# A change to a kernel

A Trainium2 kernel in raw Bass. Each change is traced through the code before it is run; then its result is given, and at the end why.

## The inputs

From the reference program:

~~~python
kernel_name = 'mk_flamingo_gated_d4_seqx_r4_8a89f1'
~~~

The reference program's inputs, by name, type and shape:

~~~text
x: float32 [8, 256, 256]
ctx_768: float32 [8, 256, 192]
mask_BxS_bk0: bool [8, 256]
g_xattn: float32 [4]
g_ffn: float32 [4]
L0_xattn_Wv: float32 [128, 256]
L0_xattn_bv: float32 [128]
L0_xattn_Wt: float32 [128, 192]
L0_xattn_bt: float32 [128]
L0_ffn_router_w: float32 [8, 256]
L0_ffn_router_b: float32 [8]
L0_ffn_w1: float32 [8, 256, 1024]
L0_ffn_b1: float32 [8, 1024]
L0_ffn_w2: float32 [8, 1024, 256]
L0_ffn_b2: float32 [8, 256]
L0_ffn_gamma: float32 [256]
L0_ffn_beta: float32 [256]
L1_xattn_Wq: float32 [256, 256]
L1_xattn_Wkv: float32 [512, 192]
L1_ffn_Wg: float32 [8, 256]
L1_ffn_W1: float32 [8, 682, 256]
L1_ffn_W2: float32 [8, 682, 256]
L1_ffn_W3: float32 [8, 256, 682]
L2_xattn_w_q: float32 [256, 1024]
L2_xattn_w_k: float32 [192, 1024]
L2_xattn_w_v: float32 [192, 1024]
L2_xattn_w_o: float32 [1024, 256]
L2_xattn_b_o: float32 [256]
L2_ffn_gate_w: float32 [8, 256]
L2_ffn_gate_bias: float32 [8]
L2_ffn_w1: float32 [8, 256, 256]
L2_ffn_w3: float32 [8, 256, 256]
L2_ffn_w2: float32 [8, 256, 256]
L2_ffn_sw1: float32 [512, 256]
L2_ffn_sw3: float32 [512, 256]
L2_ffn_sw2: float32 [256, 512]
L3_xattn_Wq: float32 [256, 256]
L3_xattn_bq: float32 [256]
L3_xattn_Wk: float32 [192, 256]
L3_xattn_bk: float32 [256]
L3_xattn_Wv: float32 [192, 256]
L3_xattn_bv: float32 [256]
L3_xattn_Wo: float32 [256, 256]
L3_xattn_bo: float32 [256]
L3_ffn_g_info: float32 [12, 2, 256]
L3_ffn_W_qkv: float32 [256, 768]
L3_ffn_W_proj: float32 [256, 256]
L3_ffn_b_proj: float32 [256]
~~~

## The kernel

This version passes the check below. Parts that the changes do not touch are left out, as marked.

~~~python
import math
from collections import defaultdict
from contextlib import ExitStack
import concourse.bass as bass
from concourse import mybir
F32 = mybir.dt.float32
U8 = mybir.dt.uint8
I32 = mybir.dt.int32
F32R = mybir.dt.float32r
ALU = mybir.AluOpType
ACT = mybir.ActivationFunctionType
AXX = mybir.AxisListType.X
RMAX = bass.bass_isa.ReduceOp.max
P = 128
B, S, D = 8, 256, 256
T = S // P
NT = B * T
DC = D // P
# ... lines 19 to 23 left out
ROWS = 256
NBLK = NT * P // ROWS
# ... lines 26 to 28 left out
BLOCKS = 8 * XROWS // ROWS + 16
F1T = -(-F1 // P)
F2 = 256
NE = 8
# ... lines 33 to 43 left out
class Attn:
    def __init__(self, name, d, qscale):
# ... lines 46 to 52 left out
        self.jobs = [j % 7 for j in range(12)]
        self.fills = self.groups // 2
class Packed:
    def __init__(self, name, qscale, mask=False, bias=False, clip=False, proj=False, own=False):
# ... lines 57 to 73 left out
        self.total = {"ct": 16 * B * ctx, "cs": 2 * B * ctx, "xs": 2 * B, "ws": 6, "qs": 2 * B, "ks": 2 * B,
# ... lines 75 to 82 left out
L1X = Packed("l1x", 0.25, mask=True)
L2X = Attn("l2x", 64, 0.125)
L3X = Packed("l3x", 0.25, bias=True, clip=True, proj=True)
L3F = Packed("l3f", 0.25, proj=True, own=True)
class Mix:
    def __init__(self, name, f, ring, cuts, slots, shared):
        self.name, self.f, self.ring, self.cuts, self.slots, self.shared = name, f, ring, cuts, slots, shared
        self.ft = -(-f // P)
        self.up = expert_size(f) - self.ft * D
        self.parts = len(cuts)
        self.first = NBLK if shared else 0
        self.jobs = [tuple(range(shared))] * self.first + [(shared + k,) for k in range(NE + DYN)]
        self.sets = shared + NE + DYN
        self.tiles = [[(w, h) for w in job for h in range(self.ft)] for job in self.jobs]
        self.a0 = [sum(len(t) for t in self.tiles[:k]) for k in range(len(self.jobs) + 1)]
# ... lines 98 to 105 stand in the diff
        for q in range(4):
            self.total[f"gt{q}"] = 16 * 2 * NT // 4
        for q in range(4):
            self.total[f"xg{q}"] = 16 * len(range(q, NE + DYN, 4))
            self.total[f"ys{q}"] = 16 * len(range(q, NE + DYN, 4))
        for q in range(ring):
            for part in range(self.parts):
                self.total[f"w{q + ring * part}"] = 16 * len(range(q, self.sets, ring))
            self.total[f"wd{q}"] = 16 * len(range(q, self.sets, ring))
    def columns(self, part):
        return slice(0 if part == 0 else self.cuts[part - 1], self.cuts[part])
    def part_of(self, h):
        return next(k for k, c in enumerate(self.cuts) if min((h + 1) * 2 * DC * P, self.up) <= c)
    def loaded(self, w, part):
        q = f"w{w % self.ring + self.ring * part}"
        return q, self.base[q] + 16 * (w // self.ring + 1)
    def down_loaded(self, w):
        q = f"wd{w % self.ring}"
        return q, self.base[q] + 16 * (w // self.ring + 1)
# ... lines 125 to 158 left out
def build(nc, a, out, layers=8):
    ctx = ExitStack()
    with ctx:
# ... lines 162 to 168 left out
        bank = [ctx.enter_context(nc.psum_tensor(f"bank{k}", [P, 512], F32)) for k in range(8)]
# ... lines 170 to 193 left out
        EW = expert_size(F1)
# ... lines 195 to 221 left out
        def halves_of(hi, lo):
            parts = [t.rearrange("p (w c f) -> p w c f", w=3, c=DC) for t in (hi, lo)]
            return [[t[:, w, :, :] for t in parts] for w in range(3)]
# ... lines 225 to 227 left out
        ew = under("ew", [P, 2, EW])
        ewl = sb("ewl", [P, 2, EW], F32R)
        w2 = under("w2", [P, 2, EW])
        ewh = sb("ewh", [P, 2, EW], F32R)
        n2q, n2k = DC * L2X.groups * P, L2X.kt * L2X.groups * P
        n2v, n2o = L2X.kt * L2X.width, L2X.width // P * D
        wq["l2x"] = w2[:, 0, 0:n2q].rearrange("p (c f) -> p c f", c=DC)
        wk["l2x"] = w2[0:L2X.kdim, 0, n2q:n2q + n2k].rearrange("p (c f) -> p c f", c=L2X.kt)
        wv["l2x"] = w2[0:L2X.kdim, 1, 0:n2v].rearrange("p (c f) -> p c f", c=L2X.kt)
        wo["l2x"] = w2[:, 1, n2v:n2v + n2o].rearrange("p (c f) -> p c f", c=L2X.width // P)
        w01 = ew[:, 0, 0:DC * F0 // 2 * 2].rearrange("p (c f) -> p c f", c=DC)
        w02 = ew[:, 1, 0:F0 // P * D].rearrange("p (c f) -> p c f", c=F0 // P)
        def set_of(e, s, w):
            flat = e[:, :, :].rearrange("p u w -> p (u w)")
            o = w % s.ring * expert_size(s.f)
            return flat[:, o:o + expert_size(s.f)]
        def weights(e, s, w, part):
            return set_of(e, s, w)[:, s.columns(part)]
# ... lines 246 to 253 stand in the diff
        arena = under("arena", [P, ARENA])
        split = sb("split", [P, ARENA], F32R)
        xn = sb("xn", [P, T, D])
        xt = sb("xt", [P, DC, S])
        ct = sb("ct", [CK, 2, S])
        bst = sb("bst", [P, T, 6]); mv = sb("mv", [P, T, 2]); rstd = sb("rstd", [P, T])
        o = [0]
        def cut(n):
            o[0] += n
            return arena[:, o[0] - n:o[0]]
        q8 = cut(8 * S).rearrange("p (g s) -> p g s", g=8)
        qT = q8
        kT = cut(8 * S).rearrange("p (g s) -> p g s", g=8)
        v = cut(T * NH * 64).rearrange("p (t n) -> p t n", t=T)
        prob = [cut(512) for _ in range(3)]
        probT = [cut(512) for _ in range(8)]
        oTs = cut(8 * S).rearrange("p (g s) -> p g s", g=8)
        on = [sb(f"on{t}", [P, D]) for t in range(T)]
        xt2 = arena[:, ARENA - DC * S:ARENA].rearrange("p (c s) -> p c s", c=DC)
        xtb = [xt, xt2]
        guided = 1200
        sq = [arena[:, guided + k * 512:guided + (k + 1) * 512] for k in range(2)]
        gprod = arena[:, guided + 1024:guided + 1536]
        ssq, ssg, inv, inv2 = (arena[:, guided + 2048 + k * NT * NH:guided + 2048 + (k + 1) * NT * NH] for k in range(4))
        hid0 = arena[:, 0:F0 // P * S].rearrange("p (c s) -> p c s", s=S)
        class Room:
            pass
        rooms = {}
        for s in (L1F, L2F):
            r = rooms[s.name] = Room()
            o[0] = 0
# ... lines 285 to 292 stand in the diff
            assert o[0] <= ARENA, (o[0], ARENA)
            r.back = arena[:, 0:2 * NT * D].rearrange("p (t d) -> p t d", d=D)
        assert o[0] <= ARENA, (o[0], ARENA)
        scr = sb("scr", [P, NT * NE * NE])
        sil = [sb(f"sil{k}", [P, ROWS]) for k in range(4)]
        tmp = scr[:, 0:D]
        z = scr[:, D:2 * D]
        nmax = sb("nmax", [P, NH + 1, T])
        esum = sb("esum", [P, NH, T])
        rec = sb("rec", [P, NH])
        recs = sb("recs", [P, T, NH])
        idle = sb("idle", [P, 3])
        pidle = sb("pidle", [P, 1])
        norms = sb("norms", [P, 2 * T])
        diag = probT[0][:, 0:T * P].rearrange("p (t q) -> p t q", t=T)
# ... lines 308 to 321 left out
        tri = sb("tri", [P, NE, NE])
        sim = sb("sim", [P, NT]); regm = sb("regm", [P, NT]); ss = sb("ss", [P, 4 * NH])
        qk4 = sb("qk4", [P, NT, 4])
        qp, kp = qk4[:, :, 0:2], qk4[:, :, 2:4]
        mrow = sb("mrow", [P, 2, S])
        bm = sb("bm", [P, NH]); rsel = sb("rsel", [P, P]); wcol = sb("wcol", [P, 1])
        def xnb(b, t):
            return xn[:, t, :] if b == 0 else on[t][:, :]
        names = ("x_in", "w0_in", "w0f_in", "att_in", "consts", "tanh", "phase", "out_done", "w3_in", "w2a_in", "w2b_in",
                 "xn", "xnT", "xt", "rq", "rd", "zero")
        g = {n: sem(n) for n in names}
        def group(p, *ns):
            return {n: sem(f"{p}_{n}") for n in ns}
        ph = {"l2x": group("l2x", "ct", "q", "k", "v", "qc", "kc", "vc", "s", "mx", "e", "pT", "pTc", "pv", "oc", "dve",
                           "y", "yr", "pn", "psum")}
# ... lines 337 to 344 stand in the diff
        for s in (L1X, L3X, L3F):
            ph[s.name] = pk
        for s, then in ((L1X, L3X), (L3X, L3F)):
            then.base.update((n, s.base[n] + s.total[n]) for n in s.total)
        table = nc.dram_tensor("rows_by_expert", (BLOCKS, ROWS, D), F32, kind="Internal").ap()
        block = ctx.enter_context(nc.Block())
        n_phase = {"l0x": 1, "l0f": 2, "l1x": 3, "l1f": 4, "l2x": 5, "l2f": 6, "l3x": 7, "sim": 8, "l3f": 9}
        order = [["l0x"], ["l0f"], ["l1x"], ["l1f"], ["l2x"], ["l2f"], ["l3x"], ["sim", "l3f"]]
        run = [n for l in order[:layers] for n in l]
        attn = {s.name: s for s in (L2X,)}
        packs = {s.name: s for s in (L1X, L3X, L3F)}
        asked, requests = {}, 0
        for n, one in (("l0x", 1 + B), ("l0f", 1 + B), ("l1x", B), ("l1f", 1), ("l2x", B), ("l2f", 1), ("l3x", B),
                       ("sim", 2)):
            asked[n] = requests
# ... lines 360 to 365 left out
        def entered(name, n):
            return n + (n_phase[name] - 1) * B
        @block.sync
        def _(sp):
# ... lines 370 to 382 left out
            def load_set(s, w, src, free_up=None, free_down=None):
# ... lines 384 to 394 left out
                for part in range(s.parts):
                    sp.dma_start(weights(ew, s, w, part), src[:, s.columns(part)]).then_inc(mo[s.loaded(w, part)[0]], 16)
                if free_down:
                    sp.wait_ge(mo["y"], free_down)
                sp.dma_start(set_of(ew, s, w)[:, s.up:], src[:, s.up:]).then_inc(mo[s.down_loaded(w)[0]], 16)
            def first_experts(s, src):
                sp.wait_ge(g["phase"], n_phase[s.name] - 1 - (1 if s.shared else 0))
                for w in range(s.ring):
                    load_set(s, w, src)
            def experts(s, src):
                m, r, at = mo, rooms[s.name], s.base
                def block(k):
                    e = k - s.first
                    if e < NE:
                        return slice(e * (XROWS // ROWS), e * (XROWS // ROWS) + 1)
                    return bass.ds(sp.value_load(dyni[0:1, 1, e - NE:e - NE + 1], min_val=0, max_val=BLOCKS - 1), 1)
                def rows_for(k):
# ... lines 412 to 416 left out
                    if e >= 4:
                        sp.wait_ge(m["tp"], at["tp"] + k - 3)
# ... lines 419 to 423 left out
                for k, job in enumerate(s.jobs):
                    e = k - s.first
                    if s.first <= k + 3 < len(s.jobs):
                        rows_for(k + 3)
                    if e >= -1:
                        for w in job:
                            if w + s.ring < s.sets:
                                load_set(s, w + s.ring, src, at["a"] + s.a0[k + 1], at["y"] + k + 1)
                    if e >= 0:
                        to = block(k)
                        sp.wait_ge(m["yo"], at["yo"] + k + 1)
                        sp.dma_start(table[to, :, :].rearrange("o (t p) d -> p (o t) d", p=P), r.y[e % 4])\
                            .then_inc(m[f"ys{e % 4}"], 16)
            def packing(s):
# ... lines 438 to 448 left out
                def rows_of(pack, hl, j, parts, done):
                    for slot, part in enumerate(parts):
                        r0 = 64 * j + 16 * slot
                        sp.dma_start(pack[r0:r0 + 16, :, :].bitcast(F32), hl[:, part, j, :].bitcast(F32)).then_inc(done, 16)
# ... lines 453 to 508 left out
        def _(pool):
# ... lines 510 to 539 left out
            for e in range(NE):
                for row, value in enumerate((e * XROWS, e * (XROWS // ROWS) + 1)):
                    nc.gpsimd.memset(ebase[:, row, e:e + 1], float(value)).then_inc(g["consts"], 1)
                    done[0] += 1
            for e in range(16):
                for row, value in enumerate((e, NE * XROWS // ROWS + e, e * ROWS)):
# ... lines 546 to 573 left out
            def split_packed(s):
                at = s.base["ws"]
                for w, r in enumerate((P, s.kdim, s.kdim)):
                    high = w16[s.name][w][0]
                    nc.gpsimd.tensor_copy(high[0:r, :, :], raw[s.name][0:r, w, :, :]).then_inc(pk["ws"], 1)
                pool.wait_ge(pk["ws"], at + 3)
                for w, r in enumerate((P, s.kdim, s.kdim)):
                    high, low = w16[s.name][w]
                    nc.gpsimd.tensor_tensor(low[0:r, :, :], raw[s.name][0:r, w, :, :], high[0:r, :, :], ALU.subtract)\
                        .then_inc(pk["ws"], 1)
            def packing(s):
# ... lines 585 to 598 left out
                def parts(dst, src, done, k):
                    nc.gpsimd.tensor_copy(dst[:, 0, :, :], src).then_inc(m[done], 1)
                    pool.wait_ge(m[done], at[done] + 2 * k + 1)
                    nc.gpsimd.tensor_tensor(dst[:, 1, :, :], src, dst[:, 0, :, :], ALU.subtract).then_inc(m[done], 1)
# ... lines 603 to 608 left out
                def context(n):
# ... lines 610 to 612 left out
                    parts(cT16, ct[:, :, :], "cs", n)
                def with_bias(n):
                    pool.wait_ge(g["xn"], entered(s.name, n) * T + T)
# ... lines 616 to 630 left out
                for n in range(-3, B + 1):
# ... lines 632 to 634 left out
                    for h in range(NH):
                        if s.clip and 0 <= n < B and by_pool(h + 1) > by_pool(h):
                            clamp(n, h)
                        if h == 4 and ahead:
                            filled("xT", n + 3)
                            parts(xT16, xt[:, :, :], "xs", n + 3)
                        if h == 9 and ahead:
                            filled("q", n + 3)
                            if n + 3 > 0:
                                pool.wait_ge(m["pq"], at["pq"] + s.loads * (n + 3))
                            parts(qhl, qf[:, :, :], "qs", n + 3)
                        if h == 10 and n + 4 < B and not s.own:
                            root({"asked": asked[s.name]}, n + 5, rstd[:, :], rstd[:, :], mhalf[:, 0:T])
                        if h == 12 and ahead:
                            filled("k", n + 3)
                            if n + 3 > 0:
                                pool.wait_ge(m["pk"], at["pk"] + s.loads * (n + 3))
                            parts(khl, kf[:, :, :], "ks", n + 3)
                        if h == 13 and s.proj and n + 4 < B:
# ... lines 654 to 674 stand in the diff
                    for w in range(2):
# ... lines 676 to 683 stand in the diff
                    split_packed(L3F)
                if not s.shared:
                    for sem_, jobs, pairs in (("w2b_in", 22, later2[2:4]), ("w2a_in", 23, later2[0:2])):
                        pool.wait_ge(m["a"], at["a"] + s.a0[jobs])
                        for dst, src in pairs:
                            pool.dma_start(dst, src).then_inc(g[sem_], 16)
                for q in range(4):
                    pool.wait_ge(m[f"ys{q}"], at[f"ys{q}"] + s.total[f"ys{q}"])
                for t in range(NT):
                    for w in range(2):
                        nc.gpsimd.indirect_dma_start(
                            r.back[:, 2 * t + w, :], None, all_rows,
                            bass.IndirectOffsetOnAxis(ap=sli[:, w, t:t + 1], axis=0)).then_inc(m[f"gt{t // 4}"], 16)
                if not s.shared:
                    for dst, src in later:
# ... lines 699 to 738 left out
        def _(dve):
# ... lines 740 to 767 left out
            def normalise(n, b):
                for t in range(T):
                    r = bass.ds(n * T + t, 1)
                    ts(xnb(b, t), x[:, n * T + t, :], mva[:, r, 0], rstda[:, r],
                       ALU.subtract, ALU.mult).then_inc(g["xn"], 1)
# ... lines 773 to 802 left out
            def feed_forward():
# ... lines 804 to 806 left out
                def step(n, b, first, last):
# ... lines 808 to 817 left out
                    for t in range(T):
                        ch.link(ts(zs[t], zs[t], mv[:, t, 0:1], rstd[:, t:t + 1], ALU.subtract, ALU.mult))
# ... lines 820 to 824 left out
            def attention(s, gi):
# ... lines 826 to 836 left out
                def front(n):
                    dve.wait_ge(g["rd"], m["asked"] + n + 1)
                    dve.wait_ge(g["xnT"], entries(s.name, n))
                    for t in range(T):
                        ts(xn[:, t, :], x[:, n * T + t, :], mv[:, t, 0:1], rstd[:, t:t + 1],
                           ALU.subtract, ALU.mult).then_inc(g["xn"], 1)
                def projected(n):
                    for j in range(s.qjobs):
                        dve.wait_ge(m["q"], n * s.qjobs + j + 1)
                        src = bank[s.jobs[j]][:, :].rearrange("p (k s) -> p k s", k=2)
# ... lines 847 to 887 left out
            def packing(s, gi):
# ... lines 889 to 906 left out
                def normal(n):
# ... lines 908 to 911 left out
                    for t in range(T):
                        r = n * T + t
                        mean, scale = (mva[:, r, 0:1], rstda[:, r:r + 1]) if s.own else (mv[:, t, 0:1], rstd[:, t:t + 1])
                        ts(xn[:, t, :], x[:, r, :], mean, scale, ALU.subtract, ALU.mult).then_inc(g["xn"], 1)
# ... lines 916 to 920 left out
                def maxima(n, c):
# ... lines 922 to 931 left out
                    for t in range(T):
                        ins = tt(nmhl[:, c, t, :, 1, :], nmf[:, c, t, :, :], nmhl[:, c, t, :, 0, :], ALU.subtract)
# ... lines 934 to 1036 left out
            def mixture(s, gi):
# ... lines 1038 to 1040 left out
                for t in range(NT):
                    ts(r.all[:, t, :], x[:, t, :], mva[:, t, 0:1], rstda[:, t:t + 1], ALU.subtract, ALU.mult)\
                        .then_inc(g["xn"], 1)
# ... lines 1044 to 1048 left out
                ch.link(tt(sel[:, :, :], lg[:, :, :], gmv.broadcast_to(full), ALU.subtract))
# ... lines 1050 to 1071 left out
                ch.link(tt(second[:, :, :], lg[:, :, :], larger[:, :, :], ALU.subtract))
# ... lines 1073 to 1081 left out
                part = [scr[:, w * NT * NE:(w + 1) * NT * NE].rearrange("p (t e) -> p t e", e=NE) for w in range(3)]
# ... lines 1083 to 1089 left out
                ch.link(tt(part[2], bank[1][:, 0:NT * NE].rearrange("p (t e) -> p t e", e=NE),
                           ebase[:, 0:1, :].broadcast_to(full), ALU.add))
                ch.link(tt(part[2][:, 1:NT, :], part[2][:, 1:NT, :], upto[0][:, 0:NT - 1, :], ALU.add))
                for w in range(2):
                    ins = tt(part[w], part[2], both[w][:, :, :], ALU.mult)
                ch.link(ins)
                for w in range(2):
                    ins = V.tensor_reduce(slf[:, w, :], part[w], AXX, ALU.add)
                ch.link(ins)
                ch.link(V.tensor_copy(sli[:, :, :], slf[:, :, :]))
                V.memset(idle[:, 0:1], 0.0).then_inc(m["sl"], 1)
# ... lines 1101 to 1111 left out
                ch.link(V.tensor_reduce(start, p3[0][:, 0:NE, :], AXX, ALU.add))
                ch.link(tt(end, start, extra, ALU.add))
                ch.link(tt(value, ebase[:, 1, :], start, ALU.subtract))
                ch.link(tt(p3[0], e3(end, 16), d3(dbase[:, 0, :], 16), ALU.is_le))
                ch.link(tt(p3[1], e3(start, 16), d3(dbase[:, 0, :], 16), ALU.is_le))
                ch.link(tt(p3[1], p3[1], p3[0], ALU.subtract))
                ch.link(tt(p3[2], e3(value, 16), d3(dbase[:, 0, :], 16), ALU.add))
                ch.link(tt(p3[2], p3[2], p3[1], ALU.mult))
                ch.link(V.tensor_reduce(dynf[:, 0, :], p3[0], AXX, ALU.add))
                ch.link(V.tensor_reduce(dynf[:, 1, :], p3[2], AXX, ALU.add))
                ch.link(stt(unused, dynf[:, 0, :], NE - 0.5, dbase[:, 1, :], ALU.is_gt, ALU.mult))
                ch.link(tt(dynf[:, 1, :], dynf[:, 1, :], unused, ALU.add))
                ch.link(ts(dynf[:, 0, :], dynf[:, 0, :], NE - 1.0, None, ALU.min))
                ch.link(V.tensor_copy(dyni[:, :, :], dynf[:, :, :]))
                V.memset(idle[:, 0:1], 0.0).then_inc(m["dy"], 1)
# ... lines 1127 to 1136 stand in the diff
                    c0 = ROWS if rr.start == 0 else 0
                    if n >= s.slots:
                        dve.wait_ge(m["y"], at["y"] + s.job_of[n - s.slots] + 1)
# ... lines 1140 to 1153 stand in the diff
                        dve.wait_ge(m["y"], at["y"] + k + 1)
                        rows = x[:, 2 * k:2 * k + 2, :]
                        stt(rows, bank[4 + k % 2][:, :].rearrange("p (t d) -> p t d", t=2), tgf[:, gi:gi + 1], rows,
                            ALU.mult, ALU.add).then_inc(m["yo"], 1)
                for t in range(NT):
                    if t % 4 == 0:
                        dve.wait_ge(m[f"gt{t // 4}"], at[f"gt{t // 4}"] + 16 * 8)
                    for w in range(2):
                        ch.link(stt(x[:, t, :], r.back[:, 2 * t + w, :], gw[:, w, t:t + 1], x[:, t, :], ALU.mult, ALU.add))
                s.total["dve"] = ch.k
                if not s.shared:
                    L2F.base["dve"] = at["dve"] + ch.k
                V.memset(idle[:, 0:1], 0.0).then_inc(g["phase"], 1)
            def guide():
                ch = Chain(dve, sm["dve"])
# ... lines 1169 to 1243 left out
        def _(act):
            A = nc.scalar.activation
            def copy(dst, src):
                return A(dst, src, ACT.Copy)
            def turned(name, n, b=0, first_bank=6):
                act.wait_ge(g["xnT"], entries(name, n) + 1)
                copy(xtb[b][:, :, :], bank[first_bank + b][:, :].rearrange("p (c s) -> p c s", c=DC))\
                    .then_inc(g["xt"], 1)
# ... lines 1252 to 1271 left out
            def attention(s):
                m = ph[s.name]
                def front(n):
                    act.wait_ge(g["xnT"], entries(s.name, n) + 1)
                    copy(xt[:, :, :], bank[7][:, :].rearrange("p (c s) -> p c s", c=DC)).then_inc(g["xt"], 1)
                def projected(n):
                    for j in range(s.qjobs):
                        act.wait_ge(m["k"], n * s.qjobs + j + 1)
                        copy(kT[:, 2 * j:2 * j + 2, :],
                             bank[s.jobs[s.qjobs + j]][:, :].rearrange("p (k s) -> p k s", k=2)).then_inc(m["kc"], 1)
                    for j in range(s.vjobs):
                        act.wait_ge(m["v"], n * s.vjobs + j + 1)
                        copy(v[:, j // 2, (j % 2) * 512:(j % 2 + 1) * 512], bank[s.jobs[2 * s.qjobs + j]][:, :])\
                            .then_inc(m["vc"], 1)
                def gathered(n, f):
                    act.wait_ge(m["pv"], n * s.groups + 2 * f + 2)
                    copy(oTs[:, 2 * f:2 * f + 2, :], bank[5 + f % 2][:, :].rearrange("p (k s) -> p k s", k=2))\
# ... lines 1289 to 1314 left out
            def packing(s):
# ... lines 1316 to 1322 left out
                def turned(n):
# ... lines 1324 to 1326 left out
                    copy(xt[:, :, :], halves(src)).then_inc(done, 1)
                def projected(what, n, dst, used, bias):
# ... lines 1329 to 1334 left out
                    else:
                        ins = copy(dst[:, :, :], halves(src))
                    ins.then_inc(done, 1)
                def values(n):
                    src, done = made("v", n)
                    copy(v16[n % 4][:, :, :].rearrange("p t (h e) -> p t h e", h=NH)[:, :, :, 0:16],
                         src[:, :].rearrange("p (t h e) -> p t h e", t=T, h=NH)).then_inc(done, 1)
                def maxima(n, c):
# ... lines 1343 to 1345 left out
                    copy(nmT[c][:, :], src[0:16, 0:S]).then_inc(done, 1)
                def gathered(n, f):
# ... lines 1348 to 1350 left out
                    copy(oT16[:, 2 * f:2 * f + 2, :], halves(bank[4])).then_inc(m["oc"], 1)
# ... lines 1352 to 1363 left out
                def register_turned(n):
# ... lines 1365 to 1367 left out
                    copy(pXT[:, :, :], src[:, 0:T * NX].rearrange("p (t q) -> p t q", t=T)).then_inc(done, 1)
                def outputs_turned(n):
# ... lines 1370 to 1372 left out
                    copy(onT[:, :, :], src[:, :].rearrange("p (k q) -> p k q", k=T * DC)).then_inc(done, 1)
                def registers(n):
# ... lines 1375 to 1379 left out
                    for j in range(2):
                        to = qx[64 * j:64 * j + 48, :].rearrange("p (r c) -> p r c", c=NX + 2)[:, :, 0:NX]
                        copy(to.rearrange("p r (g k) -> p r g k", k=NH)[:, :, :, j],
                             qpack[n % 3][64 * j:64 * j + 48, :, 0:NREG]).then_inc(m["rx"], 1)
                if s.own:
                    act.wait_ge(m["mr"], 1)
                    copy(mrow[:, :, :].rearrange("p k s -> p (k s)"), bank[4][:, :]).then_inc(m["mc"], 1)
# ... lines 1387 to 1405 left out
                        if h == 10 and 0 <= n < B:
                            gathered(n, 0)
                        if h == 10 and 0 <= n + 1 < B:
                            maxima(n + 1, 0)
                        if h == 12 and ahead:
                            projected("k", n + 3, kf, "ks", bk3)
                        if h == 13 and s.proj and 0 <= n - 1 < B:
                            outputs_turned(n - 1)
                        if h == 14 and s.own and 0 <= n + 1 < B:
                            registers(n + 1)
            def mixture(s):
                m, r, at = mo, rooms[s.name], s.base
                for n in range(B):
                    if n >= 2:
                        act.wait_ge(m["lg"], at["lg"] + n - 1)
# ... lines 1421 to 1429 stand in the diff
                    act.wait_ge(m["a"], at["a"] + n + 1)
                    if n >= 4:
                        act.wait_ge(m["hid"], at["hid"] + n - 3)
                    A(sil[n % 4][rr, :], bank[n % 4][0:rr.stop - rr.start, 0:ROWS], ACT.Silu).then_inc(m["sil"], 1)
                def results(k):
                    e = k - s.first
                    act.wait_ge(m["y"], at["y"] + k + 1)
# ... lines 1437 to 1450 stand in the diff
                        results(k)
            def guide():
                turned("sim", 0)
                def step(n, b, first, last):
                    if not last:
                        turned("sim", n + 1, 1 - b)
                    act.wait_ge(sm["prod"], n + 1)
                    if not first:
                        act.wait_ge(sm["qc"], n + 1)
                    A(sq[b], bank[b][:, :], ACT.Square).then_inc(sm["sq"], 1)
                steps(act, step)
                act.wait_ge(sm["sums"], 1)
                A(inv, ssq, ACT.Sqrt).then_inc(sm["sqrt"], 1)
            act.wait_ge(g["w0_in"], 16 * 6)
            A(tgx[:, :], gates_x[:, :], ACT.Tanh).then_inc(g["tanh"], 1)
# ... lines 1466 to 1468 left out
            act.dma_start(table.rearrange("b s d -> (b s) d").rearrange("(p k) d -> p k d", p=P),
                          mrow[:, 0:1, :].broadcast_to([P, BLOCKS * ROWS // P, D])).then_inc(g["zero"], 16)
# ... lines 1471 to 1483 left out
        def _(pe):
            mm, tr = nc.tensor.matmul, nc.tensor.transpose
            def mm3(out_, ab, cd, start, stop):
                (ah, al), (bh, bl) = ab, cd
                mm(out_, al, bh, start=start, stop=False)
                mm(out_, ah, bl, start=False, stop=False)
                return mm(out_, ah, bh, start=False, stop=stop)
            def turn(name, n, b=0, first_bank=6):
                pe.wait_ge(g["xn"], entered(name, n) * T + T)
# ... lines 1493 to 1497 left out
            def similarity():
                turn("l0x", 0)
                def rows(n):
                    pe.wait_ge(l0x["dg"], n + 1)
                    for t in range(T):
                        ins = mm(bank[5][:, t * P:(t + 1) * P], ones[:, :], diag[:, t, :], start=True, stop=True)
                    ins.then_inc(l0x["rows"], 1)
                def step(n, b, first, last):
                    if not last:
                        if not first:
                            pe.wait_ge(g["xt"], n)
                        turn("l0x", n + 1, 1 - b)
                    pe.wait_ge(g["xt"], n + 1)
                    pe.wait_ge(l0x["ct"], n * 16 + 16)
                    for c in range(DC):
                        mm(bank[0][:, 0:S], w0v[:, c, :], xtb[b][:, c, :], start=c == 0, stop=c == DC - 1)
                    for c in range(2):
                        ins = mm(bank[1][:, 0:S], w0t[:, c, :], ct[:, c, :], start=c == 0, stop=c == 1)
# ... lines 1516 to 1520 left out
                    for t in range(T):
                        mm(bank[2 + b][:, t * S:(t + 1) * S], qT[:, 0, t * P:(t + 1) * P], qT[:, 1, :],
                           start=True, stop=True)
                    for k in range(2):
                        for t in range(T):
                            c = k * T + t
                            ins = mm(bank[4][:, c:c + 1], kT[:, k, t * P:(t + 1) * P], ones[:, 0:1], start=True, stop=True)
# ... lines 1528 to 1530 left out
            def feed_forward():
                nj = F0 // P
                turn("l0f", 0, 0, 4)
                def step(n, b, first, last):
                    pe.wait_ge(g["xt"], entries("l0f", n) + 1)
                    for j in range(nj):
                        if j >= 4:
                            pe.wait_ge(l0f["hc"], n * nj + j - 3)
                        for c in range(DC):
                            ins = mm(bank[j % 4][:, 0:S], w01[:, c, j * P:(j + 1) * P], xtb[b][:, c, :],
# ... lines 1541 to 1547 left out
                    for t in range(T):
                        for j in range(nj):
                            ins = mm(bank[6 + t][:, 0:D], hid0[:, j, t * P:(t + 1) * P], w02[:, j, :],
# ... lines 1551 to 1553 left out
            def attention(s):
                m = ph[s.name]
                w_q, w_k, w_v = wq[s.name], wk[s.name], wv[s.name]
                def front(n):
                    pe.wait_ge(g["xn"], entered(s.name, n) * T + T)
                    for t in range(T):
                        for c in range(DC):
                            ins = tr(bank[7][:, c * S + t * P:c * S + (t + 1) * P], xn[:, t, c * P:(c + 1) * P],
                                     ident[:, :])
                    ins.then_inc(g["xnT"], 1)
                def project(n):
                    pe.wait_ge(g["xt"], entries(s.name, n) + 1)
                    pe.wait_ge(m["ct"], n * 16 + 16)
                    for w, what, kt_, of, mk in ((w_q, "q", DC, xt, 0), (w_k, "k", s.kt, ct, 1)):
                        for j in range(s.qjobs):
# ... lines 1569 to 1571 left out
                            for k in range(2):
                                gr = 2 * j + k
                                dst = bank[s.jobs[job]][:, k * S:(k + 1) * S]
                                for c in range(kt_):
                                    ins = mm(dst, w[:, c, gr * P:(gr + 1) * P], of[:, c, :], start=c == 0, stop=c == kt_ - 1)
# ... lines 1577 to 1579 left out
                    for j in range(s.vjobs):
# ... lines 1581 to 1586 left out
                        for c in range(s.kt):
                            ins = mm(bank[s.jobs[job]][:, :], ct[:, c, t * P:(t + 1) * P], w_v[:, c, c0:c0 + 512],
                                     start=c == 0, stop=c == s.kt - 1)
                        ins.then_inc(m["v"], 1)
                def scores(n, h):
# ... lines 1592 to 1595 left out
                    for t in range(T):
                        ins = mm(bank[h % 3][:, t * S:(t + 1) * S], qT[r0:r0 + 64, gr, t * P:(t + 1) * P],
# ... lines 1598 to 1611 left out
                def values(n, gr):
# ... lines 1613 to 1617 left out
                    for kt in range(T):
                        for j in range(s.per):
                            h = gr * s.per + j
                            r0 = j * s.rows
                            ins = mm(bank[5 + gr // 2 % 2][r0:r0 + s.d, gr % 2 * S:(gr % 2 + 1) * S],
# ... lines 1623 to 1644 left out
                def finish(n):
                    pe.wait_ge(m["oc"], (n + 1) * s.fills)
                    for t in range(T):
                        for c in range(s.groups):
                            ins = mm(bank[7][:, t * S:(t + 1) * S], oTs[:, c, t * P:(t + 1) * P],
# ... lines 1650 to 1664 left out
            def packing(s):
# ... lines 1666 to 1676 left out
                def turned(n):
                    pe.wait_ge(g["xn"], entered(s.name, n) * T + T)
                    to, done = room("xT", n)
                    for t in range(T):
                        for c in range(DC):
                            ins = tr(to[:, c * S + t * P:c * S + (t + 1) * P], xn[:, t, c * P:(c + 1) * P], ident[:, :])
                    ins.then_inc(done, 1)
                def across(what, n, j, w, of, r):
# ... lines 1685 to 1688 left out
                    for c in range(DC):
                        ins = mm3(to[:, j * S:(j + 1) * S], [t[0:r, c, j * P:(j + 1) * P] for t in w],
# ... lines 1691 to 1700 left out
                def values_of(n, t):
# ... lines 1702 to 1705 left out
                    for c in range(DC):
                        ins = mm3(to[:, t * D:(t + 1) * D], [keyed[:, u, c, t * P:(t + 1) * P] for u in range(2)],
# ... lines 1708 to 1717 left out
                def heads_of(n, h):
                    i = n * NH + h
                    if 0 <= n + 1 < B:
# ... lines 1721 to 1728 left out
                        for t in range(T):
                            ins = mm(bank[h % 2][:, t * S:(t + 1) * S], q[rows, r, t * P:(t + 1) * P], k[rows, r, :],
                                     start=True, stop=True)
                        ins.then_inc(m["s"], 1)
                    if 0 <= n < B:
# ... lines 1734 to 1742 left out
                        for t in range(T):
                            ins = mm(bank[2 + h % 2][:, t * S:(t + 1) * S], k[rows, r, t * P:(t + 1) * P], q[rows, r, :],
                                     start=True, stop=True)
                        ins.then_inc(m["st"], 1)
                def values(n, gr):
# ... lines 1748 to 1759 left out
                    for kt in range(T):
                        for j in range(4):
                            h = gr * 4 + j
                            ins = mm(bank[4][j * 32:j * 32 + s.vs, gr % 2 * S:(gr % 2 + 1) * S],
# ... lines 1764 to 1781 left out
                def finish(n):
                    filled("w", n)
                    to, done = room("y", n)
                    for t in range(T):
                        for c in range(DC):
                            ins = mm(to[:, t * D:(t + 1) * D], onT[:, t * DC + c, :], wo[s.name][:, c, :],
                                     start=c == 0, stop=c == DC - 1)
                    ins.then_inc(done, 1)
                def register_scores(n):
                    pe.wait_ge(m["rx"], at["rx"] + 2 * n + 2)
                    to, done = room("rs", n)
                    for r in range(8):
                        ins = mm(to[0:NX, 0:S], qx[:, r * NX:(r + 1) * NX], kpack[n % 3][:, r, :], start=r == 0, stop=r == 7)
# ... lines 1795 to 1801 left out
                def register_values(n):
                    filled("rt", n)
                    to, done = room("ro", n)
                    for t in range(T):
                        ins = mm(to[0:NX, 0:NH * s.vs], pXT[:, t, :], v16[n % 4][:, t, :], start=t == 0, stop=t == T - 1)
                    ins.then_inc(done, 1)
                def registers(n):
                    filled("ro", n)
                    to, done = room("rg", n)
                    mm(to[:, 0:D], rsel[0:NX, :], onx[0:NX, :], start=True, stop=True).then_inc(done, 1)
                pe.wait_ge(g["phase"], n_phase[s.name] - 1)
                pe.wait_ge(m["ws"], at["ws"] + 6)
                if s.bias:
                    pe.wait_ge(m["bv"], 1)
                    for c in range(DC):
                        ins = mm(bank[4][:, 0:D], scr[:, c * P:(c + 1) * P], wo[s.name][:, c, :], start=c == 0, stop=c == DC - 1)
                    ins.then_inc(m["bp"], 1)
                if s.own:
                    for i in range(NT):
                        r0, c0 = 32 * (i % 4), i // 4 * P
                        ins = mm(bank[4][r0:r0 + 4, c0:c0 + P], qk4[:, i, :], ident[:, :], start=True, stop=True)
# ... lines 1823 to 1860 left out
            def mixture(s, wg):
                m, r, at = mo, rooms[s.name], s.base
                name = s.name
                def logits(n):
                    pe.wait_ge(g["xt"], entries(name, n) + 1)
                    for t in range(T):
                        for c in range(DC):
                            ins = mm(bank[0][:, (n * T + t) * NE:(n * T + t + 1) * NE], xtb[n % 2][:, c, t * P:(t + 1) * P],
                                     wg[:, c, :], start=c == 0, stop=c == DC - 1)
                    ins.then_inc(m["lg"], 1)
                for n in range(B):
                    pe.wait_ge(g["xn"], entered(name, n) * T + T)
                    if n >= 2:
                        pe.wait_ge(g["xt"], entries(name, n) - 1)
                    for t in range(T):
                        for c in range(DC):
                            ins = tr(bank[6 + n % 2][:, c * S + t * P:c * S + (t + 1) * P],
                                     r.all[:, n * T + t, c * P:(c + 1) * P], ident[:, :])
                    ins.then_inc(g["xnT"], 1)
                    if n > 0:
                        logits(n - 1)
                logits(B - 1)
                pe.wait_ge(m["mk"], at["mk"] + 1)
                mm(bank[1][:, 0:NT * NE], strict[:, :], lg[:, :, :].rearrange("p t e -> p (t e)"), start=True, stop=True)
                mm(bank[1][:, NT * NE:2 * NT * NE], ones[:, :], lg[:, :, :].rearrange("p t e -> p (t e)"), start=True, stop=True)\
                    .then_inc(m["rk"], 1)
                def turned(k):
                    if k < s.first:
                        src = r.all[:, 2 * k:2 * k + 2, :]
                    else:
                        q, n = s.rows_in(k)
# ... lines 1892 to 1898 stand in the diff
                        for t in range(2):
                            ins = tr(bank[6 + k % 2][:, c * ROWS + t * P:c * ROWS + (t + 1) * P],
                                     src[:, t, c * P:(c + 1) * P], ident[:, :])
                    ins.then_inc(m["tp"], 1)
# ... lines 1903 to 1917 stand in the diff
                        q, n = s.down_loaded(w)
                        pe.wait_ge(m[q], n)
                    pe.wait_ge(m["hid"], at["hid"] + s.a0[k + 1])
                    if k >= 2:
                        pe.wait_ge(m["yo"], at["yo"] + k - 1)
                    for q in range(2):
                        for n, (w, h) in enumerate(s.tiles[k]):
                            rr = hidden_rows(s.f, h)
                            ins = mm(bank[4 + k % 2][:, q * D:(q + 1) * D],
# ... lines 1927 to 1932 stand in the diff
                for k in range(len(s.jobs)):
                    for i in range(1, len(s.tiles[k])):
                        up(k, i)
                    if k + 2 < len(s.jobs):
                        turned(k + 2)
                    if k + 1 < len(s.jobs):
                        up(k + 1, 0)
                    down(k)
            def guide():
                turn("sim", 0)
                def step(n, b, first, last):
                    if not last:
                        pe.wait_ge(g["xt"], entries("sim", n))
                        turn("sim", n + 1, 1 - b)
                    pe.wait_ge(g["xt"], entries("sim", n) + 1)
                    if not first:
                        pe.wait_ge(sm["qc"], n)
                    for t in range(T):
                        for c in range(DC):
                            ins = mm(bank[b][:, t * D:(t + 1) * D], xtb[b][:, c, t * P:(t + 1) * P], wqs[:, c, :],
# ... lines 1953 to 1974 left out
def kernel(**inputs):
# ... lines 1976 to 1984 left out
    def per_expert(w1, w2, w3):
        f = w1.shape[0]
        full, end, half = f // P * P, f % P, P // 2
        down = np.zeros((-(-f // P) * P, D), w1.dtype)
        down[0:full] = w3.T[0:full]
        parts = [rows(w[h:h + P].T, DC) for h in range(0, full, P) for w in (w1, w2)]
        if end:
            ends = np.zeros((P, D), w1.dtype)
            ends[0:end], ends[half:half + end] = w1[full:], w2[full:]
            down[full + half:full + half + end] = w3.T[full:]
            parts.append(rows(ends.T, DC))
        return np.concatenate([p.reshape(P, -1) for p in parts + [rows(down, -(-f // P))]], axis=1)
# ... lines 1997 to 2037 left out
~~~

## The check

Each version is built for the chip and then run in the instruction-level simulator with its race detector on. The run must end, and the outputs must be finite and agree with the reference within bounds. A version can fail by a data race, a semaphore race, a deadlock, NaN or inf, wrong values, a read of memory that it has not written, or a refusal by the build. The simulator fills memory that was never written with NaN and refuses most reads of bytes that still belong to an earlier tile.

## Change 1, to the kernel above

~~~diff
--- before.py
+++ after.py
@@ -98,8 +98,7 @@
         self.job_of = [k for k, t in enumerate(self.tiles) for _ in t]
         self.base = defaultdict(int)
         self.total = {"lg": B, "gd": 1, "ga": 1, "rk": 1, "mk": 1, "sl": 1, "dy": 1, "sc": 16 * 2 * NT,
-                      "wh": self.parts * self.sets, "ws": self.parts * self.sets,
-                      "tp": len(self.jobs), "xh": len(self.jobs), "xl": len(self.jobs), "y": len(self.jobs),
+                      "tp": len(self.jobs), "xh": len(self.jobs), "y": len(self.jobs),
                       "yo": len(self.jobs)}
         for n in ("a", "sil", "hid"):
             self.total[n] = self.a0[-1]
@@ -246,8 +245,7 @@
         def expert_up(s, w, h, c):
             whole = (h + 1) * P <= s.f
             o = (h * 2 * DC + c) * P
-            return [[set_of(e, s, w)[:, o + k * DC * P:o + k * DC * P + P] for e in (ewh, ewl)]
-                    for k in range(2 if whole else 1)]
+            return [set_of(ew, s, w)[:, o + k * DC * P:o + k * DC * P + P] for k in range(2 if whole else 1)]
         def expert_down(s, w):
             return set_of(ew, s, w)[:, s.up:].rearrange("p (h d) -> p h d", d=D)
         ARENA = 16 * S + T * NH * 64 + (3 + 8) * 512 + 8 * S
@@ -285,8 +283,7 @@
             r.all = cut(NT * D).rearrange("p (t d) -> p t d", d=D)
             r.hid = [cut(ROWS) for _ in range(s.slots)]
             n = o[0]
-            r.xt = [[split[:, n + k * 1024 + w * 512:n + k * 1024 + w * 512 + 512].rearrange("p (c s) -> p c s", c=DC)
-                     for w in range(2)] for k in range(2)]
+            r.xt = [arena[:, n + k * 512:n + k * 512 + 512].rearrange("p (c s) -> p c s", c=DC) for k in range(2)]
             o[0] += 2048
             r.rows = [cut(2 * D).rearrange("p (t d) -> p t d", d=D) for _ in range(4)]
             r.y = [cut(2 * D).rearrange("p (t d) -> p t d", d=D) for _ in range(4)]
@@ -337,8 +334,8 @@
         l0x = group("l0x", "fin", "ct", "vt", "vtc", "dots", "dg", "rows", "dve")
         l0f = group("l0f", "yc", "h", "hc", "y", "dve")
         mo = group("mo", "lg", "gd", "ga", "rk", "mk", "sl", "dy", "sc", "gt0", "gt1", "gt2", "gt3",
-                   "w0", "w1", "w2", "w3", "w4", "wd0", "wd1", "wd2", "wd3", "wd4", "wh", "ws", "xg0", "xg1", "xg2", "xg3",
-                   "ys0", "ys1", "ys2", "ys3", "tp", "xh", "xl", "a", "sil", "hid", "y", "yo", "dve")
+                   "w0", "w1", "w2", "w3", "w4", "wd0", "wd1", "wd2", "wd3", "wd4", "xg0", "xg1", "xg2", "xg3",
+                   "ys0", "ys1", "ys2", "ys3", "tp", "xh", "a", "sil", "hid", "y", "yo", "dve")
         L2F.base.update(L1F.total)
         sm = group("sim", "q", "sq", "qc", "prod", "sums", "sqrt", "dve", "pool")
         pk = group("pk", *L1X.total, "dve", "mr", "mc", "qi", "bv", "bp")
@@ -654,21 +651,9 @@
                             with_bias(n + 4)
             def mixture(s):
                 m, r, at = mo, rooms[s.name], s.base
-                def split_set(w):
-                    for part in range(s.parts):
-                        q, n = s.loaded(w, part)
-                        k = w * s.parts + part
-                        whole, low, high = (weights(t, s, w, part) for t in (ew, ewl, ewh))
-                        pool.wait_ge(m[q], n)
-                        nc.gpsimd.tensor_copy(high, whole).then_inc(m["wh"], 1)
-                        pool.wait_ge(m["wh"], at["wh"] + k + 1)
-                        nc.gpsimd.tensor_tensor(low, whole, high, ALU.subtract).then_inc(m["ws"], 1)
                 all_rows = table.rearrange("b s d -> (b s) d")
                 pool.wait_ge(g["phase"], n_phase[s.name] - 1)
                 root({"asked": asked[s.name]}, 1, rstda[:, :], rstda[:, :], mhalf[:, 0:NT])
-                pool.wait_ge(g["xn"], entered(s.name, 0) * T + NT)
-                for w in range(s.ring):
-                    split_set(w)
                 pool.wait_ge(g["zero"], 16)
                 pool.wait_ge(m["sl"], at["sl"] + 1)
                 for t in range(NT):
@@ -676,8 +661,6 @@
                         nc.gpsimd.indirect_dma_start(
                             all_rows, bass.IndirectOffsetOnAxis(ap=sli[:, w, t:t + 1], axis=0), r.all[:, t, :], None)\
                             .then_inc(m["sc"], 16)
-                for w in range(s.ring, s.sets):
-                    split_set(w)
                 if s.shared:
                     pool.wait_ge(g["w3_in"], 16 * 3)
                     split_packed(L3X)
@@ -1127,10 +1110,6 @@
                 for w in range(2):
                     ch.link(tt(part[w], sel[:, :, :], both[w][:, :, :], ALU.mult))
                     ch.link(V.tensor_reduce(gw[:, w, :], part[w], AXX, ALU.add))
-                def low_part(k):
-                    high, low = r.xt[k % 2]
-                    dve.wait_ge(m["xh"], at["xh"] + k + 1)
-                    tt(low, bank[6 + k % 2][:, :].rearrange("p (c s) -> p c s", c=DC), high, ALU.subtract).then_inc(m["xl"], 1)
                 def hidden(k, i):
                     n, h = s.a0[k] + i, s.tiles[k][i][1]
                     rr = hidden_rows(s.f, h)
@@ -1140,14 +1119,10 @@
                     dve.wait_ge(m["sil"], at["sil"] + n + 1)
                     tt(r.hid[n % s.slots][rr, :], sil[n % 4][rr, :], bank[n % 4][rr, c0:c0 + ROWS], ALU.mult)\
                         .then_inc(m["hid"], 1)
-                low_part(0)
-                low_part(1)
                 hidden(0, 0)
                 for k in range(len(s.jobs)):
                     for i in range(1, len(s.tiles[k])):
                         hidden(k, i)
-                    if k + 2 < len(s.jobs):
-                        low_part(k + 2)
                     if k + 1 < len(s.jobs):
                         hidden(k + 1, 0)
                     if k < s.first:
@@ -1421,9 +1396,9 @@
                     turned(s.name, n, n % 2)
                 act.wait_ge(m["gd"], at["gd"] + 1)
                 A(sel[:, :, :], sel[:, :, :], ACT.Exp).then_inc(m["ga"], 1)
-                def high_part(k):
+                def turned_rows(k):
                     act.wait_ge(m["tp"], at["tp"] + k + 1)
-                    copy(r.xt[k % 2][0], bank[6 + k % 2][:, :].rearrange("p (c s) -> p c s", c=DC)).then_inc(m["xh"], 1)
+                    copy(r.xt[k % 2], bank[6 + k % 2][:, :].rearrange("p (c s) -> p c s", c=DC)).then_inc(m["xh"], 1)
                 def silu(k, i):
                     n = s.a0[k] + i
                     rr = hidden_rows(s.f, s.tiles[k][i][1])
@@ -1437,14 +1412,14 @@
                     if e >= 4:
                         act.wait_ge(m[f"ys{e % 4}"], at[f"ys{e % 4}"] + 16 * (e // 4))
                     copy(r.y[e % 4], bank[4 + k % 2][:, :].rearrange("p (t d) -> p t d", d=D)).then_inc(m["yo"], 1)
-                high_part(0)
-                high_part(1)
+                turned_rows(0)
+                turned_rows(1)
                 silu(0, 0)
                 for k in range(len(s.jobs)):
                     for i in range(1, len(s.tiles[k])):
                         silu(k, i)
                     if k + 2 < len(s.jobs):
-                        high_part(k + 2)
+                        turned_rows(k + 2)
                     if k + 1 < len(s.jobs):
                         silu(k + 1, 0)
                     if k >= s.first:
@@ -1892,7 +1867,7 @@
                         pe.wait_ge(m[q], n)
                         src = r.rows[(k - s.first) % 4]
                     if k >= 2:
-                        pe.wait_ge(m["xl"], at["xl"] + k - 1)
+                        pe.wait_ge(m["xh"], at["xh"] + k - 1)
                     else:
                         pe.wait_ge(g["xt"], entries(name, B))
                     for c in range(DC):
@@ -1903,15 +1878,16 @@
                 def up(k, i):
                     w, h = s.tiles[k][i]
                     n = s.a0[k] + i
-                    pe.wait_ge(m["ws"], at["ws"] + w * s.parts + s.part_of(h) + 1)
+                    q, landed = s.loaded(w, s.part_of(h))
+                    pe.wait_ge(m[q], landed)
                     if i == 0:
-                        pe.wait_ge(m["xl"], at["xl"] + k + 1)
+                        pe.wait_ge(m["xh"], at["xh"] + k + 1)
                     if n >= 4:
                         pe.wait_ge(m["hid"], at["hid"] + n - 3)
                     for half in range(2 if hidden_rows(s.f, h).start == 0 else 1):
                         for c in range(DC):
-                            ins = mm3(bank[n % 4][:, half * ROWS:(half + 1) * ROWS], expert_up(s, w, h, c)[half],
-                                      [t[:, c, :] for t in r.xt[k % 2]], c == 0, c == DC - 1)
+                            ins = mm(bank[n % 4][:, half * ROWS:(half + 1) * ROWS], expert_up(s, w, h, c)[half],
+                                     r.xt[k % 2][:, c, :], start=c == 0, stop=c == DC - 1)
                     ins.then_inc(m["a"], 1)
                 def down(k):
                     for w in s.jobs[k]:
@@ -1927,6 +1903,7 @@
                                      r.hid[(s.a0[k] + n) % s.slots][rr, q * P:(q + 1) * P],
                                      expert_down(s, w)[rr, h, :], start=n == 0, stop=n == len(s.tiles[k]) - 1)
                     ins.then_inc(m["y"], 1)
+                pe.wait_ge(m["sl"], at["sl"] + 1)
                 turned(0)
                 turned(1)
                 up(0, 0)
~~~

### Trace

1. The hunks, in order.
 - `Mix.total` loses `wh`, `ws` and `xl`; `tp`, `xh`, `y` and `yo` stay at one per job.
 - `expert_up` returns one slice of `ew` per half instead of an `ewh`/`ewl` pair.
 - `r.xt` becomes two 512-column pieces of `arena`, in place of four in `split`. The reserve `o[0] += 2048` stays.
 - Group `mo` loses the semaphores `wh`, `ws` and `xl`.
 - Pool loses `split_set`, both of its loops and a wait on `g["xn"]`.
 - DVE loses `low_part` and its `xl` increments.
 - ACT's `high_part` becomes `turned_rows`, one copy from bank 6 or 7 into `r.xt[k % 2]`, then `xh`.
 - PE `turned` waits on `xh` for k >= 2.
 - PE `up` waits on a weight DMA semaphore and on `xh`, and issues one `mm` instead of three.
 - PE gains a wait on `sl` before `turned(0)`.

2. Shapes and indices in `up`. `set_of(ew, s, w)[:, o + k*256 : o + k*256 + 128]` is [128, 128]. For h=0, c=1, k=1, o=128, so columns 384:512 are taken. `per_expert` stores w1 as two chunks of 128 and then w2, so this is w2's second chunk. The moving operand `r.xt[k % 2][:, c, :]` is [128, 256], and the output is 256 fp32 columns, half a bank. For an end block the list has one entry and `half` takes only 0. Both lists agree.

3. Are the new operands legal and of matching type? `down` already multiplies an arena piece (`r.hid`) by an `ew` piece (`expert_down`) with plain `mm`, and it is the same pairing of tensors. TensorE reads both from SBUF and writes PSUM. Two c passes run with `start=c == 0, stop=c == DC - 1`. Half 1's start clears the bits of the whole bank, as the Trainium skill's PSUM page says, but it does not touch half 0's data, whose accumulation is already over. No interleaved group results.

4. Who writes `ew` before `up` reads it? `load_set` issues `sp.dma_start(weights(ew, s, w, part), ...)` with +16 on `w{w % ring + ring*part}`. `up` now waits `pe.wait_ge(m[q], landed)` with landed = base + 16*(w // ring + 1). For w=0 that is base+16, and for w=ring it is base+32. The full 16 means all data has landed. The old `ws` count also covered earlier parts of the set, while the new wait names one part. Could a tile straddle a cut? `part_of(h)` returns the part that holds the tile's end. The tiles of a set run h=0 upward on PE, so a tile starting in an earlier part follows an h-1 that waited for it. Only a first cut below 512 columns would break this for h=0. The cuts are left out, and nothing printed shows such a cut.

5. Reuse of an `ew` slot. Set w+ring is loaded with `free_up = at["a"] + s.a0[k+1]` and the down part with `free_down = at["y"] + k + 1`. The line that waits on `free_up` is left out, but the argument is computed for it. `a` is incremented by the last matmul of each `up`, and matmuls complete in program order, so the count covers the direct reads of `ew`. The earlier version needed the same value for `ewh`. For shared jobs the sets repeat with w < `shared`; their slots reload only once `e >= -1`, after the last shared job's `a`. A second increment of one `w` semaphore thus follows PE's wait for the first. There is no semaphore race.

6. Prefetch across phases. `first_experts` waits for `phase` at `n_phase - 1`, one less when shared. The base of `dve` for L2F is set `if not s.shared`, so L1F is the unshared one. L2F's first loads wait for phase 4, which DVE raises after L1F's gathers. These follow every `ys`, hence every `yo`, `y` and `up`. L2F's `up` begins after `r.all` is normalised in its own phase. Pool's `later2` loads in L1F wait for `a` at job 22 or 23; `a0[22]` and `a0[23]` mean the same as before, and L1F no longer touches `ewh` at all.

7. `r.xt` in `arena`. With n the offset after `r.hid`, the pieces are n:n+512 and n+512:n+1024, inside the reserved n:n+2048; `r.rows` begins at n+2048. Nothing else in the room is cut from that range. `r.back` covers arena 0:8192 and may overlap it, but its gathers wait for all `ys` totals. The last `ys` follows `yo`, then `y`, then the last `up` on PE. The total cut is unchanged, so space does not grow.

8. `r.xt` slot reuse. First trips: ACT copies k=0 at `tp` 1 and k=1 at `tp` 2. For k=2, `turned(2)` is issued after every `up(0, i)`, so `tp` 3 says those reads are finished; ACT then overwrites piece 0. A middle k repeats this with k-2. The last job's `turned(len-1)` comes in iteration len-3. On the read side, `up(k, 0)` waits for `xh` k+1, and the later tiles of k follow it on PE.

9. Banks 6 and 7. `turned(k)` for k >= 2 waits `xh` >= k-1, which is the copy of job k-2, the last reader of bank 6 + k%2. DVE no longer reads those banks. Jobs 0 and 1 wait for `g["xt"]` at entries(name, B), the final logit transposes.

10. Banks 0 and 1 at the start of `up`. Formerly `xl` came from DVE after all routing work, so it also protected the logits in bank 0 and the ranks in bank 1. Does anything replace that? `pe.wait_ge(m["sl"], at["sl"] + 1)` does. DVE increments `sl` after `ch.link(tt(part[2], bank[1][:, 0:NT * NE]...))` and the links that follow. The other half of bank 1 feeds the totals; `upto` is used before `sl`. Lines 1101 to 1111 after `sl` are left out and could hold a bank read, but every printed line after it uses `start`, `end`, `p3`, `sel` and `both`, none of them a bank. `logits` goes to bank 0, read into `lg`, which PE itself uses before `rk`.

11. Does the `sl` wait form a cycle? DVE reaches `sl` after `rk`, which PE raised before it waits. ACT passes `gd` with no need of `tp`. Base `sl` is 0, then 1 from `L1F.total`. No cycle.

12. Pool's removed wait on `g["xn"]`. The scatter reads `r.all`. It still waits for `sl`, which DVE raises after PE's `rk`, itself after PE's waits on `xn` for all blocks. The read is ordered. Pool may now reach `split_packed(L3X)` sooner. Its own wait on `w3_in` covers its input. Its destination's place is left out; the old order had no printed wait for PE's last `up` either, so the removed code did not guard `ewh` there.

13. Bank n%4 reuse: `up` waits `hid` n-3, DVE's read of tile n-4, which itself follows ACT's `sil`. DVE's `hidden` waits `sil` n+1, which follows `a`. With `low_part` gone nothing else in DVE's loop waited on `xh`. `r.hid` slots keep their `y` wait.

14. Values: plain fp32 products replace a three-term split, so precision does not drop. No printed line still names `xl`, or `wh` or `ws` of `mo`.

15. Weighing: the riskiest access is `up` overwriting banks 0 and 1 while DVE still routes; the new `sl` wait closes it for the printed reads. Direct reads of `ew` are closed by `pe.wait_ge(m[q], landed)`. The left-out lines after `sl` and the cuts hold the remaining doubt. The forecast is that it passes.

Verdict before the run: it passes the check (chance of passing: 86 in 100).

### Result

The version passed the check. It also gave the right result on a Trainium2 chip.

## Why change 1 passed

A near version failed with a data race:

~~~text
PsumBankConflict: PSUM bank conflict (core 0): PE WRITE(bank1) and the earlier DVE READ(bank1) both use PSUM bank 1, partitions 0-31, and nothing orders them: the earlier instruction is DVE instruction #1396 and engine PE is only synchronized with DVE instructions through #1392.
Prior Instruction I-6288 : DVE TensorCopy wait:S[mo_rk]>=2 out=[dt.float32@scr_set+384:[[1024, 128], [1, 128]]] in=[dt.float32@bank1_set+128:[[512, 128], [1, 128]]]  update:S[mo_dve]++1
[cut]
~~~

From that version to this one:

~~~diff
--- before.py
+++ after.py
@@ -1904,4 +1904,5 @@
                                      expert_down(s, w)[rr, h, :], start=n == 0, stop=n == len(s.tiles[k]) - 1)
                     ins.then_inc(m["y"], 1)
+                pe.wait_ge(m["sl"], at["sl"] + 1)
                 turned(0)
                 turned(1)
~~~

The easiest place to break was PSUM bank 1 at the start of the expert matmuls. DVE takes the ranks and totals from `bank[1]` during routing. `up` for tile n=1 writes `bank[n % 4]`, the same bank, and `if n >= 4:` gives the first four tiles no `hid` wait.

Before the change, `up` waited on `xl`. DVE raised it in `low_part(0)`, issued after the routing work, so it also ordered these reads. Its replacement, `xh`, comes from ACT, which before its copies waited for DVE's `gd` and PE's `tp`; in L2F neither follows DVE's later reads of bank 1, so there `xh` does not order them.

`pe.wait_ge(m["sl"], at["sl"] + 1)` restores the order. DVE raises `sl` after the link reading `bank[1][:, 0:NT * NE]` and the later sums. The totals are read from columns 128 up; their copy is on a left-out line, but it most likely fills `upto`, which is used before `sl`.

The near version lacks only that line. Its message names DVE #1396, a TensorCopy of `bank1_set+128` waiting for `S[mo_rk]>=2`, with PE synchronized only through #1392. The value 2 places it in the second mixture, L2F. The PE write is likely `up` at n=1. In L2F, shared job 0 reads `r.all` directly. In L1F, `turned(0)` waits for fetched rows, likely ordered after `sl` through the scatter; those waits are partly left out.

The rule is in the PSUM page: engines sharing a bank and quadrant must be ordered. The message applies it to partitions 0-31. The passing version also ran correctly on a chip; the near version on a chip is not run.

The trace in hindsight. Step 10 decided it, naming bank 1, the lost `xl` order and the `sl` wait; step 15 ranked it first.

Step 4's remark on a first cut below 512 columns is true for h=0, but its claim that a tile starting in an earlier part follows an h-1 that waited for it is not general. If a later tile starts exactly at a cut and another cut lies inside it, its first part is waited for by no tile; two cuts inside one tile likewise leave the middle part unwaited, since `part_of` names only the part holding the tile's end. Step 10 is false in saying that every printed line after `sl` uses only `start`, `end`, `p3`, `sel` and `both`: some use `dynf` and `dyni`, and the job loop reads `bank[n % 4]` and `bank[4 + k % 2]`, though those reads are ordered by `sil`, `hid`, `y` and `yo`.

Steps 4, 5, 10 and 12 leaned on left-out cuts, the `free_up` wait, the lines after `sl`, and the packed weights' place. The simulator pass shows no fault there in the run made. The correct chip run shows right values, but does not by itself prove every order.

To carry over. When a semaphore from one engine is replaced by one from another, list every earlier access of the first engine that the old wait also ordered, above all PSUM banks reused by the first tiles that have no reuse wait.
